# A change to a kernel

A Trainium2 kernel in raw Bass. Each change is traced through the code before it is run; then its result is given, and at the end why.

## The inputs

The reference program's inputs, by name, type and shape:

~~~text
x: float32 [8, 256, 512]
ctx_2048: float32 [8, 256, 512]
mask_Bx1x2048_bf1: bool [8, 1, 512]
mask_1x1xSxS2_fc1: float32 [1, 1, 256, 256]
mask_Bx1xSxS2_ff1: float32 [8, 1, 256, 256]
L0_xattn_Wq: float32 [256, 256]
L0_xattn_bq: float32 [256]
L0_xattn_Wk: float32 [256, 256]
L0_xattn_bk: float32 [256]
L0_xattn_Wv: float32 [256, 256]
L0_xattn_bv: float32 [256]
L1_xattn_ln1_s: float32 [512]
L1_xattn_ln1_b: float32 [512]
L1_xattn_w_qkv: float32 [512, 1536]
L1_xattn_b_qkv: float32 [1536]
L1_xattn_w_ao: float32 [512, 512]
L1_xattn_b_ao: float32 [512]
L1_xattn_ln2_s: float32 [512]
L1_xattn_ln2_b: float32 [512]
L1_xattn_w_q: float32 [512, 512]
L1_xattn_b_q: float32 [512]
L1_xattn_w_kv: float32 [512, 1024]
L1_xattn_b_kv: float32 [1024]
L1_xattn_w_co: float32 [512, 512]
L1_xattn_b_co: float32 [512]
L1_xattn_ln3_s: float32 [512]
L1_xattn_ln3_b: float32 [512]
L1_xattn_w1: float32 [512, 2048]
L1_xattn_b1: float32 [2048]
L1_xattn_w2: float32 [2048, 512]
L1_xattn_b2: float32 [512]
~~~

## The kernel

This version passes the check below. Parts that the changes do not touch are left out, as marked.

~~~python
from contextlib import ExitStack
import numpy as np
import concourse.bass as bass
from concourse import mybir
F32 = mybir.dt.float32
F32R = mybir.dt.float32r
U8 = mybir.dt.uint8
I32 = mybir.dt.int32
ALU = mybir.AluOpType
ACT = mybir.ActivationFunctionType
AX = mybir.AxisListType.X
P = 128
NB = 8
S = 256
D = 512
NH = 16
SB = S // P
DC = D // P
HG = 4
NG = NH // HG
# ... lines 21 to 31 left out
ONE_AT, FAR_AT, FAR_OFF = range(3)
# ... lines 33 to 35 left out
    def __init__(self, sem, per, before=0):
        self.sem, self.per, self.before = sem, per, before
# ... lines 38 to 47 left out
def inverse_root_step(eng, links, part, var, y, u):
# ... lines 49 to 51 left out
    if part == 0:
        linked(eng.tensor_scalar(y.bitcast(I32), var.bitcast(I32), 1, None, ALU.logical_shift_right))
        linked(eng.tensor_scalar(y.bitcast(I32), y.bitcast(I32), -1, ROOT_GUESS, ALU.mult, ALU.add))
    else:
        linked(eng.tensor_tensor(u, y, y, ALU.mult))
        linked(eng.scalar_tensor_tensor(out=u, in0=u, scalar=-0.5, in1=var, op0=ALU.mult, op1=ALU.mult))
        linked(eng.scalar_tensor_tensor(out=var if part == 3 else y, in0=u, scalar=1.5, in1=y, op0=ALU.add, op1=ALU.mult))
def layer0(nc, d, g):
    GROUPS = NB * NG
    PAIRS = GROUPS // 2
    LAG = 13
    RING, PROBS, OUTS = 4, 4, 3
    FINISH = 5
    X, ident, row, moments, ps = g["X"], g["ident"], g["row"], g["moments"], g["ps"]
    z, x_mean, x_var, six, two = g["z0"], g["x_mean"], g["x_var"], g["six"], g["two"]
    SC, ST, VB, MB = 0, 4, 6, 7
    LAST = NB - 1
    def turn_step(w):
        return 1 if w < GROUPS else 2
    def items_at(w, s):
        if s in (3, 6) and w % 2 == 0 and w // 2 + 1 < PAIRS:
            return [("q" if s == 3 else "k", w // 2 + 1, (0, 1))]
        if s == turn_step(w) and 0 <= w - 1 < GROUPS:
            return [("turn", w - 1, (0, 1))]
        if s == 6 and w % 4 == 3 and w + 1 < GROUPS:
            return [("v", (w + 1) // 2, (0, 1))]
        if s == 6 and w % 4 == 1 and w < GROUPS:
            return [("v", w // 4 * 2 + 1, (0, 1))]
        if s == 5 and w == 0:
            return [("v", 0, (0, 1))]
        return []
    head = [("k", 0), ("q", 0)]
    items = head + [x[:2] for w in range(GROUPS + 3) for s in range(8) for x in items_at(w, s) if 0 in x[2]]
    number = {x: n for n, x in enumerate(items)}
    with ExitStack() as ctx:
        def sb(name, shape, dt=F32):
            return ctx.enter_context(nc.sbuf_tensor(name, shape, dt))
        def sem(name):
            return g["whole"].enter_context(nc.semaphore("l0_" + name))
        std_a = sb("std_a", [P, SB, D])
        mean_a = sb("mean_a", [P, SB, D])
# ... lines 93 to 99 stand in the diff
            pass
        w0 = sb("w0", [P, SB, 3 * S])
        c_in = sb("c_in", [P, 2, SB, D])
        m_in = sb("m_in", [P, NB, D], U8)
        far = sb("far", [P, D])
        mask[2] = sb("mask2", [P, D])
        ring = sb("ring", [P, RING, 4, D], F32R)
        q_rows, k_rows = ring[:, :, 0:2, :], ring[:, :, 2:4, :]
        mean_in[0] = sb("mean_in0", [P, SB, D])
        second[0] = sb("second0", [P, SB, D])
        shares_of = sb("shares_of", [P, 2, 2, D], F32R)
        scrap = sb("scrap", [P, D])
        b0 = sb("b0", [P, 2, SB])
        bv0 = sb("bv0", [P, S])
        ident_r = sb("ident_r", [P, P], F32R)
        nmax = sb("nmax", [P, 2, DC, HG])
        wide = sb("wide", [P, DC, P], F32R)
        top = sb("top", [P, 2, D], F32R)
        v = sb("v", [P, DC, NH, 4 * HD0])
        prob = sb("prob", [P, PROBS, 2, D])
# ... lines 120 to 125 stand in the diff
        wide_tops = wide[:, :, 0:2 * HG].rearrange("p j (h e) -> p j h e", e=2)
        s_set = sem("set")
        s_wk, s_wq, s_wv = sem("wk"), sem("wq"), sem("wv")
        s_ident = sem("ident")
        s_first_bits = sem("first_bits")
        s_first_c, s_first_x = sem("first_c"), sem("first_x")
        s_head = {x: sem(f"head_{x[0]}") for x in head}
        s_big = sem("big")
        s_wself = [sem(f"wself{k}") for k in range(3)]
        s_wh, s_wl = sem("w_hi"), sem("w_lo")
        s_xh, s_xl = sem("x_hi"), sem("x_lo")
        s_ch, s_cl = sem("c_hi"), sem("c_lo")
        s_load = [sem(f"load{k}") for k in range(2)]
        s_bits = sem("bits")
        s_zero = sem("zero")
        s_const = sem("const")
        s_one = sem("one")
        s_far_out = sem("far_out")
        s_first_out = {name: sem("first_out_" + name) for name in "qk"}
        s_first_in = [sem(f"first_in{p}") for p in range(2)]
        s_out = {name: sem("rows_" + name) for name in "qk"}
        s_top = [sem(f"top{p}") for p in range(2)]
        s_ring = {name: [sem(f"ring_{name}{k}") for k in range(RING)] for name in "qk"}
        s_score = sem("score")
        s_max = sem("max")
        s_hi = sem("hi")
        s_wide = sem("wide")
        s_st = sem("st")
        s_exp = sem("exp")
# ... lines 155 to 167 left out
        s_mask = sem("mask")
        s_far = sem("far")
        s_masked = sem("masked")
# ... lines 171 to 200 left out
        def regrouped(n, k):
            times, by_pool = (n - k + OUTS) // OUTS, 2 * (GROUPS - 2) // OUTS
# ... lines 203 to 210 left out
        g["gates"] = {
# ... lines 212 to 215 left out
            "turn before last": [(s_free, freed("turn", GROUPS - 2))],
            "last turn": [(s_free, freed("turn", GROUPS - 1))],
            "maxima": [(s_max, 8 * GROUPS)],
            "turned but one": [(s_st, 8 * (GROUPS - 1))],
            "turned scores": [(s_st, 8 * GROUPS)],
            "values out": [(s_vout, 2 * GROUPS)],
            "regroups": [x for k in range(OUTS) for x in regrouped(2 * GROUPS - 1, k)],
            "moments": [(s_fin, FINISH * LAST + 3)],
            "finished": [(s_fin, FINISH * NB)],
        }
    def regroup(eng, n):
        b, G, p = n // (2 * NG), n // 2 % NG, n % 2
        eng.wait_ge(s_vout, n + 1)
        if G == 0 and p == 0 and b >= 2:
            eng.wait_ge(s_fin, FINISH * (b - 2) + 3)
        done = (s_re if n < 2 * (GROUPS - 2) else s_last_re)[n % OUTS]
        for k in range(2):
            head = HG * G + 2 * p + k
            at = HD0 * (head % (NH // 2))
            base = 2 * QD * k
            eng.dma_start(d["sums0"][b % 2, head:head + 1, :], v_out[base + 2 * HD0:base + 2 * HD0 + 1, n % OUTS, :])\
               .then_inc(done, DMA)
            for j, dst in enumerate((mean_in, second)):
                eng.dma_start(dst[b % 2][at:at + HD0, G // 2, :], v_out[base + HD0 * j:base + HD0 * (j + 1), n % OUTS, :])\
                   .then_inc(done, DMA)
    def sync(eng, lead):
        def load(b):
            eng.dma_start(c_in[:, b % 2, :, :], d["ctx"][b].rearrange("(h p) t -> p h t", p=P)).then_inc(s_load[b % 2], DMA)
            eng.dma_start(X[:, b, :, :], d["x"][b].rearrange("(h p) t -> p h t", p=P)).then_inc(s_load[b % 2], DMA)
# ... lines 245 to 249 left out
        def far_out(b):
# ... lines 251 to 257 left out
            constants_out(1, far, s_far_out, 0, RING if b else 1)
        def rows_out(name, m, slots=(0, 1)):
            k, at = "qk".index(name), slice(2 * m % RING + slots[0], 2 * m % RING + slots[-1] + 1)
# ... lines 261 to 269 left out
            for part, row in ((0, 0), (0, 48), (1, 16)) if name == "q" else ((0, 0), (0, 16), (1, 48)):
                eng.dma_start(d["rows0"][k, at].rearrange("s p (i r) t -> (s p i) r t", r=ROWS)[:, row:row + HD0, :],
# ... lines 272 to 278 left out
        def first_rows_in(name, p):
            k = "qk".index(name)
# ... lines 281 to 283 left out
        def rows_in(name, n):
            k = "qk".index(name)
# ... lines 286 to 298 left out
        bits = d["mask0"].rearrange("b o t -> o b t").broadcast_to([P, NB, D])
        eng.dma_start(c_in[:, 0, :, :], d["ctx"][0].rearrange("(h p) t -> p h t", p=P)).then_inc(s_first_c, DMA)
        eng.dma_start(w0[:, :, S:2 * S], d["w0"][:, :, S:2 * S]).then_inc(s_wk, DMA)
        eng.dma_start(X[:, 0, :, :], d["x"][0].rearrange("(h p) t -> p h t", p=P)).then_inc(s_first_x, DMA)
# ... lines 303 to 314 left out
        constants_out(1, far, s_far_out, 1, 2)
# ... lines 316 to 320 left out
        constants_out(1, far, s_far_out, 2, RING)
        eng.dma_start(m_in[:, 1:, :], bits[:, 1:, :]).then_inc(s_bits, DMA)
# ... lines 323 to 340 left out
        for w in range(GROUPS + 3):
# ... lines 342 to 344 left out
            if 0 <= w - 1 < GROUPS:
                tops_in(w - 1)
            if w % NG == 3 and b >= 0 and w < GROUPS:
                shares_back(b)
            if GROUPS <= w < GROUPS + 2:
                regroup(eng, 2 * (w - 2))
            lead(w, False)
            if GROUPS <= w < GROUPS + 2:
                regroup(eng, 2 * (w - 2) + 1)
# ... lines 354 to 364 left out
            if w == GROUPS + 2:
# ... lines 366 to 371 left out
            if w == GROUPS - 2:
# ... lines 373 to 377 left out
    def tensor(eng, lead):
        def item(name, n, parts=(0, 1)):
# ... lines 380 to 390 left out
            if name in "qk":
                col = slice(P * half, P * (half + 1))
                if b == 0:
                    if half == 0 and 0 in parts:
                        eng.wait_ge(s_first_x if name == "q" else s_first_c, DMA)
                    for c in parts:
                        src = X[:, 0, c, :] if name == "q" else c_in[:, 0, c, :]
                        mm = eng.matmul(bank, (wq if name == "q" else wk)[:, c, col], src,
                                        start=(c == 0), stop=(c == SB - 1))
                else:
                    k = "qk".index(name)
# ... lines 402 to 451 left out
        def put_off(w, s):
            return w < GROUPS and 0 < s < 7 and any(x[0] != "turn" for x in items_at(w, s))
# ... lines 454 to 461 left out
        for w in range(GROUPS + 2):
            for s in range(8):
                N = 8 * w + s
                M = N - LAG
                if w < GROUPS:
# ... lines 467 to 475 left out
                if 0 <= M < 8 * GROUPS:
# ... lines 477 to 482 left out
                for m in reversed(kept if not put_off(w, s) else []):
                    if 0 <= m < 8 * GROUPS:
# ... lines 485 to 489 left out
    def vector(eng, lead):
# ... lines 491 to 497 left out
        def low_x(b, c):
            eng.wait_ge(s_xh, b)
            eng.tensor_tensor(x_lo[:, c, :], X[:, b, c, :], x_hi[:, c, :].bitcast(F32), ALU.subtract).then_inc(s_xl, 1)
# ... lines 501 to 504 left out
        def rest_of(name, m):
            k = "qk".index(name)
            eng.wait_ge(s_high[name], m + 1)
            eng.scalar_tensor_tensor(out=shares_of[:, k, 1, :], in0=bank_of(name, m), scalar=b0[:, k, m % 2:m % 2 + 1],
                                     in1=shares_of[:, k, 0, :].bitcast(F32), op0=ALU.add, op1=ALU.subtract)\
               .then_inc(evicted(name, m), 1)
        def maxima(N):
            n, j, p, at = N // 8, N % 4, N % 8 // 4, SC + 2 * (N % 2)
            eng.wait_ge(s_score, N + 1)
            eng.tensor_reduce(nmax[:, n % 2, j, 2 * p:2 * p + 2], ps[:, at:at + 2, :], AX, ALU.max,
                              negate=True).then_inc(s_max, 1)
        def spread_maxima(n):
            eng.wait_ge(s_max, 8 * n + 8)
            if n:
                made(eng, "turn", n - 1)
            else:
                eng.wait_ge(s_zero, 1)
            eng.tensor_copy(wide_tops[:, :, :, 0], nmax[:, n % 2, :, :]).then_inc(s_hi, 1)
            eng.wait_ge(s_hi, n + 1)
            eng.tensor_tensor(wide_tops[:, :, :, 1], nmax[:, n % 2, :, :],
                              wide_tops[:, :, :, 0].bitcast(F32), ALU.subtract).then_inc(s_wide, 1)
        def values(n):
            b, hf = n // 2, n % 2
            made(eng, "v", n)
            if b:
                eng.wait_ge(s_pv, 8 * (NG * (b - 1) + 2 * hf + 2))
            half = slice(NH // 2 * hf, NH // 2 * (hf + 1))
            eng.tensor_tensor(v[:, :, half, 0:HD0],
                              ps[:, MB, :].rearrange("p (c h e) -> p c h e", c=DC, e=HD0),
                              bv0[:, P * hf:P * (hf + 1)].rearrange("p (h e) -> p h e", e=HD0)[:, None, :, :]
                              .broadcast_to([P, DC, NH // 2, HD0]), ALU.add).then_inc(s_free, 1)
# ... lines 536 to 543 stand in the diff
            if b == 0 and h == 0:
                eng.wait_ge(s_const, 6 * DMA)
            eng.tensor_tensor_reduce(scrap[:], X[:, b, h, :], X[:, b, h, :], 1.0, 0.0,
                                     ALU.mult, ALU.add, sums[:, b, 1, h:h + 1]).then_inc(links.sem, 1)
            eng.wait_ge(links.sem, links.after())
        def moments_of_x(b):
            eng.reciprocal(cnt[:, b, 1:2], cnt[:, b, 0:1]).then_inc(links.sem, 1)
            eng.wait_ge(links.sem, links.after())
            eng.tensor_scalar(x_mean[:, b, :], sums[:, b, 0, :], cnt[:, b, 1:2], None, ALU.mult).then_inc(links.sem, 1)
            eng.wait_ge(links.sem, links.after())
            eng.tensor_scalar(x_var[:, b, :], sums[:, b, 1, :], cnt[:, b, 1:2], None, ALU.mult).then_inc(links.sem, 1)
            eng.wait_ge(links.sem, links.after())
            eng.tensor_tensor(sums[:, b, 2, :], x_mean[:, b, :], x_mean[:, b, :], ALU.mult).then_inc(links.sem, 1)
            eng.wait_ge(links.sem, links.after())
            eng.tensor_tensor(x_var[:, b, :], x_var[:, b, :], sums[:, b, 2, :], ALU.subtract).then_inc(links.sem, 1)
            eng.wait_ge(links.sem, links.after())
            eng.tensor_scalar(x_var[:, b, :], x_var[:, b, :], 0.0, EPS, ALU.max, ALU.add).then_inc(s_stat, 1)
        def shares(b):
            eng.wait_ge(s_z, DMA * (b + 1))
            eng.reciprocal(z[:], z[:]).then_inc(s_rz, 1)
        def positive_variance(b):
            eng.wait_ge(s_fin, FINISH * b + 3)
            eng.tensor_scalar(std_a[:], std_a[:], 0.0, None, ALU.max).then_inc(s_relu, 1)
        def normal_x(b):
            eng.wait_ge(s_root, b + 1)
            eng.reciprocal(x_var[:, b, :], x_var[:, b, :]).then_inc(links.sem, 1)
            eng.wait_ge(links.sem, links.after())
            for h in range(SB):
                ins = eng.tensor_scalar(X[:, b, h, :], X[:, b, h, :], x_mean[:, b, h:h + 1], x_var[:, b, h:h + 1],
                                        ALU.subtract, ALU.mult)
# ... lines 574 to 580 stand in the diff
            eng.bn_aggr(two[:], six[:]).then_inc(links.sem, 1)
            eng.wait_ge(links.sem, links.after())
            eng.tensor_scalar(moments[:, b, h, :], two[:], 1.0, None, ALU.mult)
        eng.memset(v[:, :, :, 2 * HD0:4 * HD0], 1.0).then_inc(s_ones, 1)
        eng.wait_ge(s_set, 2 * DMA)
        rest_of("k", 0)
        rest_of("q", 0)
        eng.wait_ge(s_ident, DMA)
        eng.tensor_copy(ident_r[:], ident[:])
        for w in range(GROUPS + 2):
            for s in range(8):
                if w < GROUPS:
                    maxima(8 * w + s)
                if w % 2 == 0 and s in (4, 7) and w // 2 + 1 < PAIRS:
                    rest_of("q" if s == 4 else "k", w // 2 + 1)
                if w == 1 and s in (2, 3):
                    low_weights(s - 2)
                if w % NG == 1 and w // NG + 1 < NB and s in (4, 5):
                    low_x(w // NG + 1, s - 4)
                if w % NG == 1 and w // NG + 1 < NB and s in (6, 7):
                    low_context(w // NG + 1, s - 6)
                if s == 7 and w % 2:
                    for x in items_at(w, 6):
                        values(x[1])
                if (w, s) == (0, 6):
                    values(0)
                if s == 7:
                    if w < GROUPS:
                        spread_maxima(w)
                b = w // NG
                if w % NG == 3 and b < NB:
                    if s in (2, 4):
                        masked_x(b, s // 2 - 1)
                if w % NG == 0 and 0 <= b - 1 < NB:
                    if s in (0, 1):
                        squares_of_x(b - 1, s)
                    if s == 3:
# ... lines 618 to 629 stand in the diff
        def late(run, m):
            if (run, m) == (0, 2):
                shares(LAST)
            if (run, m) == (0, 6):
                all_regrouped(eng, 2 * GROUPS - 1)
                eng.wait_ge(s_rw, NB * SB * DMA)
                late_product(mean_a[:], mean_in[1][:], rz[:], ALU.mult)
            if (run, m) == (0, 7):
                late_product(second[1][:], second[1][:], rz[:], ALU.mult)
            if (run, m) == (0, 9):
                eng.wait_ge(s_msq, NB)
                eng.wait_ge(s_fin, FINISH * LAST + 2)
                late_product(std_a[:], second[1][:], std_a[:], ALU.subtract)
            if (run, m) == (0, 10):
                positive_variance(LAST)
            if (run, m) == (3, 12):
                normal_x(LAST)
            if (run, m) == (4, 9):
                eng.wait_ge(s_xn, NB)
                late_product(X[:, LAST, :, :], X[:, LAST, :, :], std_a[:], ALU.mult)
            if (run, m) == (4, 10):
                eng.wait_ge(s_fin, FINISH * LAST + 4)
                late_product(X[:, LAST, :, :], X[:, LAST, :, :], mean_a[:], ALU.add)
            if run == 4 and m in (11, 12):
                last_mask(LAST, m - 11)
        return late
    def scalar(eng, lead):
        def exponentials(M):
            eng.wait_ge(s_st, M + 1)
            if M >= PROBS:
                eng.wait_ge(s_pv, M - PROBS + 1)
            eng.activation(prob[:, M % PROBS, :, :], ps[:, ST:ST + 2, :], ACT.Exp,
# ... lines 662 to 674 stand in the diff
            made(eng, name, m)
            if m:
                written(eng, name, m - 1)
            eng.activation(shares_of[:, k, 0, :], bank_of(name, m), ACT.Identity, bias=b0[:, k, m % 2:m % 2 + 1])\
               .then_inc(s_high[name], 1)
        def take_turn(n):
            made(eng, "turn", n)
            if n >= 2:
                for p in range(2):
                    eng.wait_ge(s_top[p], 2 * DMA * (n - 1))
            eng.activation(top[0:2 * HG, n % 2, :], ps[0:2 * HG, MB, :], ACT.Copy).then_inc(s_free, 1)
        def take_values(n):
            eng.wait_ge(s_pv, 4 * n + 4)
            if n >= OUTS:
                for done, value in regrouped(n - OUTS, n % OUTS):
                    eng.wait_ge(done, value)
            eng.activation(v_out[:, n % OUTS, :], ps[:, VB, :], ACT.Copy).then_inc(s_vout, 1)
        def high_x(b):
            arrived(eng, b)
            made(eng, "q", 2 * b - 1)
            eng.activation(x_hi[:], X[:, b, :, :], ACT.Copy).then_inc(s_xh, 1)
        def high_context(b):
            made(eng, "k", 2 * b - 1)
            eng.activation(c_hi[:], c_in[:, b % 2, :, :], ACT.Copy).then_inc(s_ch, 1)
        def high_weights(k):
            eng.activation(w_terms[k][0], w0[:, :, S * k:S * (k + 1)], ACT.Copy).then_inc(s_wh, 1)
        def mean_squared(b):
            eng.wait_ge(s_fin, FINISH * b + 1)
            eng.activation(std_a[:], mean_a[:], ACT.Square).then_inc(s_msq, 1)
# ... lines 704 to 708 left out
        eng.dma_start(row[:], d["row"]).then_inc(s_set, DMA)
        eng.dma_start(b0[:], d["b0"]).then_inc(s_set, DMA)
        eng.dma_start(ident[:], d["ident"]).then_inc(s_ident, DMA)
        eng.dma_start(m_in[:, 0:1, :], d["mask0"].rearrange("b o t -> o b t").broadcast_to([P, NB, D])[:, 0:1, :])\
           .then_inc(s_first_bits, DMA)
        eng.wait_ge(s_set, 2 * DMA)
        eng.activation(loaded[:], b0[:, 0, 0:1], ACT.Identity)
        eng.wait_ge(s_zero, 1)
        eng.activation(scrap[:], wide[:].rearrange("p j c -> p (j c)").bitcast(F32), ACT.Identity,
                       bias=row[:, ONE_AT:ONE_AT + 1]).then_inc(s_one, 1)
        masks(0)
        high_of("k", 0)
        high_of("q", 0)
        taken(eng, "q", 0)
        for part, at in ((0, 0), (0, 48), (1, 16)):
            eng.dma_start(d["rows0"][0, 0:1].rearrange("s p (i r) t -> (s p i) r t", r=ROWS)[:, at:at + HD0, :],
                          shares_of[0:ROWS, 0, part, :].bitcast(F32)).then_inc(s_first_out["q"], DMA)
        for w in range(GROUPS + 2):
            b = w // NG
            for s in range(8):
                M = 8 * w + s - LAG
                if w % 2 == 0 and s in (4, 7) and w // 2 + 1 < PAIRS:
                    high_of("q" if s == 4 else "k", w // 2 + 1)
                if 0 <= M < 8 * GROUPS:
                    exponentials(M)
                if s == 0 and w % NG == 2 and b + 1 < NB:
                    masks(b + 1)
                if s in (1, 5) and 0 <= w - 2 < GROUPS:
                    take_values(2 * (w - 2) + s // 4)
                if s == turn_step(w) and 0 <= w - 1 < GROUPS:
                    take_turn(w - 1)
                if w == 1 and s in (0, 1):
                    high_weights(s)
                if w % NG == 1 and b + 1 < NB:
                    if s == 2:
# ... lines 744 to 752 stand in the diff
            if (run, m) == (0, 8):
                mean_squared(LAST)
            if (run, m) == (3, 9):
                roots(LAST)
        return late
    def gpsimd(eng):
        def squares(n):
            taken(eng, "v", n)
            half = slice(NH // 2 * (n % 2), NH // 2 * (n % 2 + 1))
            vv = v[:, :, half, 0:HD0]
            eng.tensor_tensor(v[:, :, half, HD0:2 * HD0], vv, vv, ALU.mult).then_inc(s_sq, 1)
        def by_halves(out, a, b, op):
            for h in range(SB):
                ins = eng.tensor_tensor(out[:, h, :], a[:, h, :], b[:, h, :], op)
            ins.then_inc(s_fin, 1)
        def finish_shares(b, k):
            if k == 0:
                all_regrouped(eng, 2 * NG * b + 2 * NG - 1)
                eng.wait_ge(s_rw, (b + 1) * SB * DMA)
                by_halves(mean_a, mean_in[b % 2], rz, ALU.mult)
            else:
                by_halves(second[b % 2], second[b % 2], rz, ALU.mult)
        def finish_variance(b):
            eng.wait_ge(s_msq, b + 1)
            eng.wait_ge(s_fin, FINISH * b + 2)
            by_halves(std_a, second[b % 2], std_a, ALU.subtract)
        def finish_x(b, k):
            rows = X[:, b, :, :]
            if k == 0:
                eng.wait_ge(s_xn, b + 1)
                by_halves(rows, rows, std_a, ALU.mult)
            else:
                eng.wait_ge(s_fin, FINISH * b + 4)
                by_halves(rows, rows, mean_a, ALU.add)
        eng.memset(wide[:].bitcast(F32), 0.0).then_inc(s_zero, 1)
        eng.wait_ge(s_ones, 1)
        squares(0)
        for w in range(GROUPS):
# ... lines 791 to 812 stand in the diff
def attention(nc, d, g):
    STEPS, UNITS, RUNS = 16, 8, 2 * NB
    X, ident, moments, rstd, ps = g["X"], g["ident"], g["moments"], g["rstd"], g["ps"]
    SC, PT, OB, IB, TB = 0, 2, 4, 7, 6
    SCALE = float(HD1) ** -0.5
    AHEAD = [("q", 0), ("k", 0), ("q", 1), ("k", 1), ("v", 0), ("v", 1)]
    ROLES = ("q", "k", "v", "out")
    TERMS = ((0, 0), (0, 1), (1, 0))
    UNREAD = {(3, 11): 9}
    def item_at(run, m):
        if m == 1 and 0 < run < RUNS:
            return ("k", 1, run)
        if m in (3, 5) and run:
            return ("out", m // 5, run - 1)
        at = {7: ("q", 0), 9: ("k", 0), 11: ("v", 0), 13: ("v", 1), 15: ("q", 1)}
        if m in at and run + 1 < RUNS:
            return at[m] + (run + 1,)
        return None
    G0 = NB * NG
    LOTS = [(None, (0, 0, 5)), (3, (0, 5, 7)), (5, (0, 7, 8), (1, 0, 4)), (9, (1, 4, 8)), (13, (2, 0, 5)),
            (None, (2, 5, 8))]
    FIRST = {2: ((2, 0),), 3: ((2, 1),), 4: ((2, 2),), 5: ((2, 3),), 13: ((3, 0),), 14: ((3, 1),), 15: ((3, 2), (3, 3))}
    CROSS = {1: ((2, 0), (2, 1)), 2: ((2, 2), (2, 3)), 3: ((0, 0), (0, 1)), 5: ((0, 2), (0, 3)),
             6: ((1, 0), (1, 1)), 7: ((1, 2), (1, 3))}
    PLACE = ((0, 1, 2, 3), (1, 2, 0, 3))
    LATER = {9: ((3, 0),), 10: ((3, 1),), 11: ((3, 2),), 12: ((3, 3),)}
    def pieces_at(run, m):
        of = {0: FIRST, NB - 1: CROSS, NB: LATER}.get(run, {})
        return [(1 if run else 0, role, c) for role, c in of.get(m, ())]
    items = [x + (0,) for x in AHEAD] + [item_at(run, m) for run in range(RUNS + 1) for m in range(STEPS)
# ... lines 843 to 845 left out
        def sb(name, shape, dt=F32):
            return ctx.enter_context(nc.sbuf_tensor("at_" + name, shape, dt))
# ... lines 848 to 1006 left out
    def tensor(eng):
# ... lines 1008 to 1040 left out
        def item(name, n, run, parts=(0, 1)):
# ... lines 1042 to 1045 left out
            role, layer = ROLES.index(name), run // NB
# ... lines 1047 to 1109 left out
        def lead(w, s, after):
            step = 8 * (w - G0) + s
            if not after:
                if step == 2:
                    taken(eng, "q", 0, 0)
                return
            if step in (-4, -2):
                turn_x(0, (step + 4) // 2)
            if step == 0:
                gate(eng, "q weights")
            if step == 3:
                gate(eng, "last turn")
                gate(eng, "k weights")
            if step == 9:
                gate(eng, "v weights")
            ahead = [0, 1, 3, 4, 5, 6, 7, 8, 9, 10, 11, 12]
            if step in ahead:
                n, part = divmod(ahead.index(step), 2)
# ... lines 1128 to 1132 left out
        def runs(then):
# ... lines 1134 to 1137 left out
            for run in range(RUNS):
                for m in range(STEPS):
# ... lines 1140 to 1155 left out
                    for part, step in enumerate((m + 1, m)):
                        if step % 2 and item_at(run, step):
                            item(*item_at(run, step), (part,))
# ... lines 1159 to 1172 left out
    def vector(eng):
        links = Links(s_link)
        links.start(0)
        def mask_off(n):
            eng.tensor_scalar(off[:], masks[n % 2][:], 1.0, -OFF, ALU.subtract, ALU.mult).then_inc(s_off, 1)
# ... lines 1178 to 1180 left out
        def maxima(run, m):
            i, j, at = m % 2, m // 2 % 2, STEPS * run + m
            eng.wait_ge(s_score, at + 1)
            eng.scalar_tensor_tensor(out=t[:, i, :, :], in0=ps[:, SC + i, :].rearrange("p (h k) -> p h k", h=2), scalar=-SCALE,
                                     in1=masks[mask_of(run)][:, j, :][:, None, :].broadcast_to([P, 2, S]),
                                     op0=ALU.mult, op1=ALU.mult).then_inc(s_t, 1)
            eng.wait_ge(s_t, at + 1)
            for k in range(2):
                ins = eng.tensor_tensor_reduce(t[:, i, k, :], t[:, i, k, :], off[:, j, :], 1.0, NEVER,
                                               ALU.add, ALU.min, nmax[:, m % 4, k:k + 1])
            ins.then_inc(s_max, 1)
        def variances(n):
            for layer, first, last in LOTS[n][1:]:
                eng.tensor_scalar(rstd[:, layer, first:last, :], moments[:, first:last, :, 1], EPS, None, ALU.add)\
                   .then_inc(links.sem, 1)
                eng.wait_ge(links.sem, links.after())
            inverse_roots(n, 0)
        def inverse_roots(n, part):
            lot = LOTS[n][1:]
            at = slice(SB * (NB * lot[0][0] + lot[0][1]), SB * (NB * lot[-1][0] + lot[-1][2]))
            size = at.stop - at.start
            inverse_root_step(eng, links, part, rstd[:].rearrange("p n b s -> p (n b s)")[:, at], guess[:, 0, 0:size],
                              guess[:, 1, 0:size])
        def layer_norm(run):
            b = run % NB
            for s in range(SB):
                eng.tensor_scalar(xn[:, s, :], X[:, b, s, :], moments[:, b, s, 0:1],
                                  rstd[:, run // NB, b, s:s + 1], ALU.subtract, ALU.mult).then_inc(s_xn, 1)
# ... lines 1209 to 1212 left out
        def residual(run, s):
            made(eng, "out", s, run)
            rows = X[:, run % NB, s, :]
            eng.tensor_tensor(rows, out_bank(run, s), rows, ALU.add).then_inc(s_free, 1)
# ... lines 1217 to 1219 left out
            eng.tensor_tensor(rows, rows, b_rows[run // NB][:, 0, :], ALU.add).then_inc(s_part, 1)
        def statistics(run, s):
            eng.wait_ge(s_part, 2 * run + s + 1)
            eng.bn_stats(six[:], X[:, run % NB, s, :]).then_inc(links.sem, 1)
            eng.wait_ge(links.sem, links.after())
            eng.bn_aggr(moments[:, run % NB, s, :], six[:]).then_inc(links.sem, 1)
            eng.wait_ge(links.sem, links.after())
        def low_x(run, n):
            eng.wait_ge(s_x, 2 * run + n + 1)
            half = slice(2 * n, 2 * n + 2)
            eng.tensor_tensor(x_lo[:, half, :], xn[:, :, S * n:S * (n + 1)], x_hi[:, half, :].bitcast(F32),
                              ALU.subtract).then_inc(s_xlo, 1)
        def low_context(run, n):
            eng.wait_ge(s_chi, 2 * (run - NB) + n + 1)
            half = slice(2 * n, 2 * n + 2)
            eng.tensor_tensor(c_lo[:, half, :], raw_context(run - NB)[:, half, :], c_hi[:, half, :].bitcast(F32),
                              ALU.subtract).then_inc(s_clo, 1)
        def normal(run, G):
            eng.wait_ge(s_taken, NG * run + G + 1)
            eng.wait_ge(s_pv, UNITS * run + 2 * G + 2)
            if NG * run + G >= 2:
                eng.wait_ge(s_hlo, NG * run + G - 1)
            eng.tensor_tensor(h_raw[:, G % 2, :], ps[:, OB + G % 2, 0:S], rz_wide[:], ALU.mult).then_inc(s_norm, 1)
        def low_heads(run, G):
            eng.wait_ge(s_hhi, NG * run + G + 1)
            eng.scalar_tensor_tensor(out=h_lo[:, G, :], in0=h_raw[:, G % 2, :],
                                     scalar=g["b_feat"][:, 4 + run // NB, G:G + 1], in1=h_hi[:, G, :].bitcast(F32),
                                     op0=ALU.add, op1=ALU.subtract).then_inc(s_hlo, 1)
        def low_weights(layer, role, c):
            if layer == 0 and c == 0 and role < 3:
                made(eng, ROLES[role], 1, 0)
            eng.wait_ge(s_whi, 4 * (4 * layer + PLACE[layer][role]) + c + 1)
            eng.tensor_tensor(weights(1, role)[:, c, :], weights(2, role)[:, c, :],
# ... lines 1253 to 1262 stand in the diff
                high_parts(0, "q", 0)
            if step == 3:
                gate(eng, "loads")
                mask_off(0)
            if step == 5:
                high_parts(0, "k", 0)
            if step == 8:
                high_parts(0, "q", 1)
            if step == 9:
                eng.wait_ge(s_turned, 2)
                layer_norm(1)
            if step == 10:
                high_parts(0, "k", 1)
            for n in {11: (0,), 12: (1, 2), 13: (3,)}.get(step, ()):
                for c in range(2):
                    low_weights(0, n // 2, 2 * (n % 2) + c)
        def runs(late, then):
            maxima(0, 0)
            maxima(0, 1)
            for run in range(RUNS):
                for m in range(STEPS):
                    u, T = m // 2, m // 4
                    if m == 2 and run:
                        low_heads(run - 1, 3)
                    if m + 2 < STEPS:
                        maxima(run, m + 2)
                    elif run + 1 < RUNS:
                        if m + 2 == STEPS and run + 1 >= NB:
                            eng.wait_ge(s_max, STEPS * (run + 1))
# ... lines 1292 to 1329 left out
                    for n, of in enumerate(LOTS):
                        if (run, m) == (of[0], 9):
                            variances(n)
                        if run == of[0] and m in (10, 11, 12):
                            inverse_roots(n, m - 9)
# ... lines 1335 to 1352 left out
        def roots():
            last = len(LOTS) - 1
            variances(last)
            for part in range(1, 4):
                inverse_roots(last, part)
        return lead, runs, roots
    def scalar(eng):
        def probabilities(run, m):
            T, j, p = m // 4, m // 2 % 2, m % 2
            eng.wait_ge(s_max, STEPS * run + m + 1)
            for i in range(2):
                ins = eng.activation(prob[:, m % 2, i, :], t[:, p, i, :], ACT.Exp, scale=-1.0,
                                     bias=nmax[:, m % 4, i:i + 1],
                                     accum_out=z[:, T % 2, j, 2 * p + i:2 * p + i + 1])
            ins.then_inc(s_exp, 1)
        def take(name, n, run):
# ... lines 1369 to 1374 left out
            for T in range(2):
                ins = eng.activation(low[:, k, T, :].bitcast(F32), ps[:, IB, S * T:S * (T + 1)], ACT.Identity,
                                     bias=g["b_feat"][:, 2 * layer + k, 2 * n + T:2 * n + T + 1])
            ins.then_inc(s_free, 1)
        def take_x(run, n):
            eng.wait_ge(s_turned, 2 * run + n + 1)
            gb = g["gb"][:, run // NB, :, :]
            for c in range(2 * n, 2 * n + 2):
                for dst in ((x_hi[:, c, :], raw_x(c)) if run else (first_x(c),)):
                    ins = eng.activation(dst, ps[:, TB if run else IB, S * (c % 2):S * (c % 2 + 1)], ACT.Identity,
                                         bias=gb[:, 1, c:c + 1], scale=gb[:, 0, c:c + 1])
            ins.then_inc(s_x, 1)
        def high_context(run, n):
# ... lines 1388 to 1392 left out
            eng.activation(c_hi[:, half, :], raw_context(run - NB)[:, half, :], ACT.Copy).then_inc(s_chi, 1)
        def high_heads(run, G):
# ... lines 1395 to 1399 left out
            eng.activation(h_hi[:, G, :], h_raw[:, G % 2, :], ACT.Identity,
                           bias=g["b_feat"][:, 4 + run // NB, G:G + 1]).then_inc(s_hhi, 1)
        def values(run, n):
# ... lines 1403 to 1405 left out
            eng.activation(v[:, run % 2, n, :], ps[:, IB, :], ACT.Copy).then_inc(s_free, 1)
# ... lines 1407 to 1409 left out
        def high_weights(layer, role, c):
# ... lines 1411 to 1415 left out
            eng.activation(weights(0, role)[:, c, :], weights(2, role)[:, c, :], ACT.Copy).then_inc(s_whi, 1)
        def widen(run, T):
# ... lines 1418 to 1420 left out
            eng.activation(rz_cols[:], rz[:][:, :, :, None].broadcast_to([P, SB, HG, QD]), ACT.Copy).then_inc(s_cols, 1)
        def take_spread(run, T):
# ... lines 1423 to 1425 left out
            eng.activation(rz_wide[:], ps[:, TB, 0:S], ACT.Copy).then_inc(s_taken, 1)
        def lead(w, s):
            step = 8 * (w - G0) + s
            if step == -3:
                gate(eng, "loads")
            if step in (-3, -1):
                take_x(0, (step + 3) // 2)
            if step in (1, 4, 7, 9):
                take(*AHEAD[(1, 4, 7, 9).index(step)], 0)
            if step == 11:
                values(0, 0)
            for n in {8: (0,), 10: (1,), 11: (2, 3)}.get(step, ()):
# ... lines 1438 to 1441 left out
        def runs(late, then):
            values(0, 1)
            probabilities(0, 0)
            for run in range(RUNS):
                for m in range(STEPS):
# ... lines 1447 to 1453 left out
                    if m % 4:
# ... lines 1455 to 1457 left out
                        eng.activation(probT[:, u % 2, 2 * (m % 2):2 * (m % 2) + 2, :, :]
                                       .rearrange("p h c q -> p (h c q)"), ps[:, PT + m % 2, :], ACT.Copy)\
# ... lines 1460 to 1502 left out
def mlp(nc, d, g):
    X, ident, moments, rstd, ps = g["X"], g["ident"], g["moments"], g["rstd"][:, 2, :, :], g["ps"]
# ... lines 1505 to 1511 left out
    with ExitStack() as ctx:
        def sb(name, shape, dt=F32):
            return ctx.enter_context(nc.sbuf_tensor("mlp_" + name, shape, dt))
# ... lines 1515 to 1580 left out
        def place(batch):
            return next((k, unit.index(batch)) for k, unit in enumerate(UNITS) if batch in unit)
        def parts_of_x(unit):
            return (pair_hi, pair_lo) if len(unit) > 1 else (x_hi, x_lo)
        def part_of_x(batch, k):
            unit = UNITS[place(batch)[0]]
            x = parts_of_x(unit)[k]
            return x[:, :, unit.index(batch), :] if len(unit) > 1 else x[:]
# ... lines 1589 to 1594 left out
    def tensor(eng):
# ... lines 1596 to 1660 left out
        def rest():
            for u, unit in enumerate(UNITS):
                first, ahead = u == 0, UNITS[u + 1] if u + 1 < len(UNITS) else ()
                for n in range(products(unit)):
                    if n > 2 or not first:
                        hidden(unit, n, first)
                    if n in TURNS[:len(ahead)]:
                        turn(ahead[TURNS.index(n)], 0, False)
                        turn(ahead[TURNS.index(n)], 1, False)
# ... lines 1670 to 1675 left out
    def scalar(eng):
        def take_x(batch, n, first):
# ... lines 1678 to 1685 left out
            for c in range(2):
                ins = eng.activation(whole_x(batch)[:, 2 * n + c, :], x_bank(batch, n, first)[:, S * c:S * (c + 1)],
                                     ACT.Identity, bias=g["gb"][:, 2, 1, 2 * n + c:2 * n + c + 1],
                                     scale=g["gb"][:, 2, 0, 2 * n + c:2 * n + c + 1])
            ins.then_inc(s_x.sem, 1)
        def high_x(batch):
            eng.wait_ge(s_h.sem, s_h.at(UNITS[place(batch)[0]][0] - 1, NI))
            eng.wait_ge(s_x.sem, s_x.at(batch, 2))
            eng.activation(part_of_x(batch, 0), whole_x(batch), ACT.Copy).then_inc(s_x_hi.sem, 1)
        def high_w1(n):
# ... lines 1696 to 1698 left out
            eng.activation(w1(0, n), share_in(0, n), ACT.Copy).then_inc(s_w1_hi, 1)
        def high_w2(n):
# ... lines 1701 to 1703 left out
            eng.activation(w2(0, n), share_in(1, n), ACT.Copy).then_inc(s_w2_hi, 1)
        def gelu(unit, n, first):
# ... lines 1706 to 1709 left out
            if len(unit) > 1:
                ins = eng.activation(h[:, n % RING, :, :], ps[:, HIDDEN[n % 2], :].rearrange("p (i t) -> p i t", i=2),
                                     ACT.Gelu_apprx_tanh, bias=g["b1"][:, n:n + 1])
            else:
                for i in range(2):
                    ins = eng.activation(h[:, n % RING, i, :], ps[:, HIDDEN[n % 2], S * i:S * (i + 1)],
                                         ACT.Gelu_apprx_tanh, bias=g["b1"][:, 2 * n + i:2 * n + i + 1])
# ... lines 1717 to 1724 left out
        def rest():
            for u, unit in enumerate(UNITS):
                first, ahead = u == 0, UNITS[u + 1] if u + 1 < len(UNITS) else ()
                for n in range(products(unit)):
# ... lines 1729 to 1739 left out
                    if n in TURNS[:len(ahead)]:
                        for k in range(2):
                            take_x(ahead[TURNS.index(n)], k, False)
# ... lines 1743 to 1763 left out
    def vector(eng):
        def layer_norm(batch, first):
# ... lines 1766 to 1770 left out
            for s in range(SB):
                eng.tensor_scalar(xn[:, s, :], X[:, batch, s, :], moments[:, batch, s, 0:1],
                                  rstd[:, batch, s:s + 1], ALU.subtract, ALU.mult).then_inc(s_xn.sem, 1)
# ... lines 1774 to 1805 left out
        def biased(batch):
            for s in range(SB):
                eng.tensor_tensor(X[:, batch, s, :], X[:, batch, s, :], b2[:], ALU.add).then_inc(s_biased.sem, 1)
        def rest(roots):
            for u, unit in enumerate(UNITS):
# ... lines 1811 to 1837 left out
                for j, batch in enumerate(unit):
                    for s in range(SB):
                        eng.wait_ge(s_biased.sem, s_biased.at(batch, s + 1))
                        eng.tensor_tensor(X[:, batch, s, :], ps[:, YB + SB * j + s, :], X[:, batch, s, :], ALU.add)\
# ... lines 1842 to 1845 left out
    def sync(eng):
# ... lines 1847 to 1854 left out
        for batch in range(NB):
            for s in range(SB):
                eng.wait_ge(s_res.sem, s_res.at(batch, s + 1))
                eng.dma_start(d["out"][batch].rearrange("(s p) n -> p s n", p=P)[:, s, :], X[:, batch, s, :])\
# ... lines 1859 to 1861 left out
def build(nc, d):
    with ExitStack() as ctx:
        g = {"whole": ctx}
        g["ps"] = ctx.enter_context(nc.psum_tensor("ps", [P, 8, 512], F32))
        def keep(until, name, shape, dt=F32):
            g[name] = until.enter_context(nc.sbuf_tensor(name, shape, dt))
        keep(ctx, "X", [P, NB, SB, D])
# ... lines 1869 to 1871 left out
        keep(ctx, "row", [P, 3])
# ... lines 1873 to 1926 left out
def kernel(**inputs):
# ... lines 1928 to 1939 left out
    row = np.zeros((P, 3), np.float32)
    row[:, ONE_AT] = np.where(where == 0, 1.0, 0.0)
    row[:, FAR_AT] = np.where(where == 0, FAR, 0.0)
    row[:, FAR_OFF] = np.where(where == 0, -FAR, np.where((where == 1) | (where == 2), 1.0, 0.0))
    arrays = {
# ... lines 1945 to 1947 left out
        "mask0": a["mask_Bx1x2048_bf1"].view(np.uint8),
# ... lines 1949 to 1965 left out
        "row": row,
# ... lines 1967 to 1978 left out
~~~

## The check

Each version is built for the chip and then run in the instruction-level simulator with its race detector on. The run must end, and the outputs must be finite and agree with the reference within bounds. A version can fail by a data race, a semaphore race, a deadlock, NaN or inf, wrong values, a read of memory that it has not written, or a refusal by the build. The simulator fills memory that was never written with NaN and refuses most reads of bytes that still belong to an earlier tile.

## Change 1, to the kernel above

~~~diff
--- before.py
+++ after.py
@@ -93,7 +93,7 @@
         mean_in = [None, sb("mean_in1", [P, SB, D])]
         second = [None, sb("second1", [P, SB, D])]
         rz = sb("rz", [P, SB, D])
-        mask = [None, sb("mask1", [P, D]), None]
+        mask = [None, sb("mask1", [P, D]), None, None]
         v_out = sb("v_out", [P, OUTS, D])
         mask[0] = sb("mask0", [P, D])
         with nc.sbuf_tensor("w_lo0", [P, SB, 3 * S], F32R) as w_lo0:
@@ -120,6 +120,7 @@
         sums = sb("sums", [P, NB, 3, SB])
         cnt = sb("cnt", [P, NB, 2])
         loaded = sb("loaded", [P, 1])
+        mask[3] = sb("mask3", [P, D])
         x_hi, x_lo, c_hi, c_lo, w_hi0 = (g[name + "0"] for name in ("x_hi", "x_lo", "c_hi", "c_lo", "w_hi"))
         w_terms = [[w[:, :, S * k:S * (k + 1)] for w in (w_hi0, w_lo0)] for k in range(2)]
         wq, wk, wv = (w0[:, :, S * k:S * (k + 1)] for k in range(3))
@@ -536,8 +537,8 @@
         def masked_x(b, h):
             if h == 0:
                 made(eng, "q", 2 * b + 1)
-                eng.tensor_reduce(cnt[:, b, 0:1], mask[b % 3][:], AX, ALU.add)
-            eng.tensor_tensor_reduce(X[:, b, h, :], X[:, b, h, :], mask[b % 3][:], 1.0, 0.0, ALU.mult, ALU.add,
+                eng.tensor_reduce(cnt[:, b, 0:1], mask[b % 4][:], AX, ALU.add)
+            eng.tensor_tensor_reduce(X[:, b, h, :], X[:, b, h, :], mask[b % 4][:], 1.0, 0.0, ALU.mult, ALU.add,
                                      sums[:, b, 0, h:h + 1]).then_inc(links.sem, 1)
             eng.wait_ge(links.sem, links.after())
         def squares_of_x(b, h):
@@ -574,7 +575,7 @@
             ins.then_inc(s_xn, 1)
         def last_mask(b, h):
             eng.wait_ge(s_fin, FINISH * (b + 1))
-            eng.tensor_tensor(X[:, b, h, :], X[:, b, h, :], mask[b % 3][:], ALU.mult).then_inc(s_masked, 1)
+            eng.tensor_tensor(X[:, b, h, :], X[:, b, h, :], mask[b % 4][:], ALU.mult).then_inc(s_masked, 1)
             eng.wait_ge(s_masked, SB * b + h + 1)
             eng.bn_stats(six[:], X[:, b, h, :]).then_inc(links.sem, 1)
             eng.wait_ge(links.sem, links.after())
@@ -618,12 +619,14 @@
                         moments_of_x(b - 1)
                 if w % NG == 2 and 0 <= b - 1 < NB and s == 5:
                     shares(b - 1)
-                if w % NG == 0 and 0 <= b - 2 < LAST and s == 2:
+                if w % NG == 0 and 0 <= b - 2 < LAST and s == (5 if w < GROUPS else 3):
                     positive_variance(b - 2)
-                if w % NG == 0 and 0 <= b - 2 < LAST and s == (6 if w < GROUPS else 5):
+                if w % NG == 1 and 0 <= b - 2 < LAST - 1 and s == 7 or (w, s) == (GROUPS, 6):
                     normal_x(b - 2)
-                if w % NG == 1 and 0 <= b - 2 < LAST and s in ((5, 6) if w < GROUPS else (2, 3)):
-                    last_mask(b - 2, (s + 1) % 3)
+                if w % NG == 2 and 0 <= b - 2 < LAST - 1 and s in (6, 7):
+                    last_mask(b - 2, s - 6)
+                if w == GROUPS + 1 and s in (4, 5):
+                    last_mask(b - 2, s - 4)
                 lead(w, s)
         def late_product(out, a, b, op):
             eng.tensor_tensor(out, a, b, op).then_inc(s_fin, 1)
@@ -662,13 +665,13 @@
                            scale=float(HD0) ** -0.5).then_inc(s_exp, 1)
         def masks(b):
             eng.wait_ge(s_bits if b else s_first_bits, DMA)
-            if b >= 3:
-                eng.wait_ge(s_masked, SB * (b - 2))
-            eng.activation(mask[b % 3][:], m_in[:, b, :], ACT.Copy).then_inc(s_mask, 1)
+            if b >= 4:
+                eng.wait_ge(s_masked, SB * (b - 3))
+            eng.activation(mask[b % 4][:], m_in[:, b, :], ACT.Copy).then_inc(s_mask, 1)
             if b:
                 eng.wait_ge(s_far_out, 2 * DMA * (b + 2))
             eng.wait_ge(s_mask, b + 1)
-            eng.activation(far[:], mask[b % 3][:], ACT.Identity, bias=row[:, FAR_OFF:FAR_OFF + 1],
+            eng.activation(far[:], mask[b % 4][:], ACT.Identity, bias=row[:, FAR_OFF:FAR_OFF + 1],
                            scale=row[:, FAR_AT:FAR_AT + 1]).then_inc(s_far, 1)
         def high_of(name, m):
             k = "qk".index(name)
@@ -744,9 +747,9 @@
                         high_x(b + 1)
                     if s == 4:
                         high_context(b + 1)
-                if s == 6 and w % NG == 3 and 0 <= b - 1 < LAST:
-                    mean_squared(b - 1)
-                if s == 3 and w % NG == 0 and 0 <= b - 2 < LAST:
+                if s == 1 and w % NG == 0 and 0 <= b - 2 < LAST:
+                    mean_squared(b - 2)
+                if s == 5 and w % NG == 1 and 0 <= b - 2 < LAST - 1 or (w, s) == (GROUPS, 4):
                     roots(b - 2)
                 lead(w, s)
         def late(run, m):
@@ -791,22 +794,21 @@
             n, b = w - 2, w // NG
             if n >= 0:
                 regroup(eng, 2 * n)
-            if w % NG == 3 and 0 <= b - 1 < LAST:
-                finish_shares(b - 1, 0)
-                finish_shares(b - 1, 1)
-            if n >= 0 and w % NG == 3:
-                regroup(eng, 2 * n + 1)
-            if w % NG == 3 and 0 <= b - 1 < LAST:
-                finish_variance(b - 1)
+            if w % NG == 0 and 0 <= b - 2:
+                finish_variance(b - 2)
             if w % NG == 0 and 0 < b < NB:
                 squares(2 * b)
             if w % NG == 2 and b < NB:
                 squares(2 * b + 1)
-            if n >= 0 and w % NG < 3:
-                regroup(eng, 2 * n + 1)
-            if w % NG == 0 and 0 <= b - 2:
+            if w % NG == 2 and 0 <= b - 2:
                 finish_x(b - 2, 0)
                 finish_x(b - 2, 1)
+            if n >= 0:
+                regroup(eng, 2 * n + 1)
+            if w % NG == 3 and 0 <= b - 1 < LAST:
+                finish_shares(b - 1, 0)
+                finish_shares(b - 1, 1)
+        finish_variance(LAST - 1)
         finish_x(LAST - 1, 0)
         finish_x(LAST - 1, 1)
     return {"sync": sync, "tensor": tensor, "vector": vector, "scalar": scalar, "gpsimd": gpsimd}
@@ -1253,10 +1255,10 @@
                               weights(0, role)[:, c, :].bitcast(F32), ALU.subtract).then_inc(s_wlo, 1)
         def lead(w, s):
             step = 8 * (w - G0) + s
-            if step == -47:
+            if step == -37:
                 variances(0)
-            if step in (-46, -41, -40):
-                inverse_roots(0, (-46, -41, -40).index(step) + 1)
+            if step in (-35, -34, -33):
+                inverse_roots(0, (-35, -34, -33).index(step) + 1)
             if step == -6:
                 layer_norm(0)
             if step == 2:
~~~

### Trace

1. The hunks in order.
 - `mask` becomes a list of four, and `mask3` [128, 512] fp32 is allocated last in layer0 (2048 bytes per partition).
 - `masked_x`, `last_mask` and `masks` index `b % 4` instead of `b % 3`. The wait in `masks` becomes `s_masked >= SB * (b - 3)` for b >= 4.
 - On Vector, `positive_variance`, `normal_x` and `last_mask` move later.
 - On Scalar, `mean_squared` and `roots` move later.
 - On GpSimd, `finish_variance`, `finish_x`, `finish_shares` and `regroup(2n+1)` are reordered, and `finish_variance(LAST - 1)` now follows the loop.
 - In attention's Vector lead, `variances(0)` moves to step -37 and its roots to -35, -34, -33.

2. Does `s_fin` still count in its meaning order? For batch c, GpSimd does `finish_shares(c)` at w = 4c+7, `finish_variance(c)` at 4c+8 and `finish_x(c)` at 4c+10. The next shares come at 4c+11.
 - c = 0: w = 7, 8, 10 give s_fin 1, 2, then 3, then 4, 5. c = 3: w = 19, 20, 22.
 - c = 6: shares at w = 31, then variance and x after the loop, reaching 35. The late batch takes 36 to 40.
 `FINISH * b + k` keeps its meaning.

3. Can the new order deadlock? Middle trip, c = 3.
 - GpSimd at w = 19 issues `regroup(34)` and `regroup(35)`, then waits for the regroups of batch 3 and for `s_rw`. Scalar at (20,1) runs `take_values(36)` and then `mean_squared(3)`, which waits s_fin >= 16, set by GpSimd's w = 19.
 - GpSimd at w = 20 waits vout 37, then `s_msq >= 4`. Both come from Scalar (20,1), in that code order.
 - Vector (20,5) waits s_fin 18. Scalar (21,5) takes the roots. Vector (21,7) waits `s_root`, after `maxima` and `spread_maxima(21)` are already issued. GpSimd at w = 22 waits `s_xn >= 4`, and Vector (22,6),(22,7) waits s_fin 20.
 Every wait points to an earlier place. The body of `roots` and the middle of `tensor` are left out, but no printed wait closes a cycle.

4. Tail, c = 6. Scalar (32,1) squares, the variance follows the GpSimd loop, and Vector (32,3) waits s_fin 33. Then Scalar (32,4), Vector (32,6) and Vector (33,4),(33,5) follow. The precedence of `and ... or (w, s) == (GROUPS, 6)` gives b-2 = 6 there, and no second call arises at w = 33 because 6 < 6 is false. Each batch is treated once.

5. Is the moved `regroup(2n+1)` a semaphore race with `all_regrouped(8c+7)`? Regroup m+3 needs `s_vout >= m+4`, and `take_values(m+3)` first waits for regroup m to be complete. So two regroups on one `s_re[k]` are never in flight together. The `mean_in`/`second` reuse at n = 8b waits s_fin 5(b-2)+3, reached at w = 4b, before w = 4b+2. Nothing breaks here.

6. Are moments of batches 0 to 4 ready for `variances(0)`? `last_mask(4)` now runs at (26,6),(26,7), and step -37 is (27,3). The last `tensor_scalar(moments...)` raises no semaphore, so a later wait on Vector is needed. The Trainium skill warns, on its Vector engine page, that the DRAIN alone does not make a same-engine read-after-write safe. `masked_x(6, 0)` at (27,2) ends with `eng.wait_ge(links.sem, links.after())`, behind the write and before the read. The roots end at -33, and `layer_norm(0)` is at -6.

7. Reuse of a mask slot: `masks(b)` at w = 4b-2 waits `SB * (b - 3)`, that is, `last_mask(b-4)` complete. For b = 4 (w = 14, s = 0) it wants 2, from `last_mask(0)` at (10,7). For b = 7 (w = 26) it wants 8, from `last_mask(3)` at (22,7). With b % 4 the count matches the slot.

8. Which buffer does each late batch now use?
 - Before: b = 7 used `mask[1]`, b = 6 used `mask[0]`, b = 5 used `mask[2]`.
 - After: b = 7 uses `mask[3]`, b = 6 `mask[2]`, b = 5 `mask[1]`, b = 4 `mask[0]`.
 `last_mask(LAST, m - 11)` runs at attention's run 4, m = 11, 12. The suspicion is whether the bytes still belong to layer0 then.

9. Layer0's tensors come from its own `with ExitStack() as ctx`, while attention allocates `"at_" + name` in another. With stack allocation, as the released `w_lo0` scope suggests, attention's tensors lie over layer0's. The printed order shows care about this. `std_a`, `mean_a`, `mean_in1`, `second1`, `rz` and `mask1` come first. They are exactly the operands of `late`: `mean_in[1]`, `second[1]`, `rz`, and 7 % 3 = 1. Next come `v_out` and `mask0`, used at w = 32 and 33, where 6 % 3 = 0. `w0`, `c_in`, `m_in`, `far` and `mask2` lie behind them and were finished near w = 29. `mean_in0` and `second0` are also in the later part.

10. The change takes batches 7 and 6 off those early places. `mask3` stands after `prob`, `sums`, `cnt` and `loaded`, and is read at run 4. `mask2`, behind `far`, is now read at (33,4) and (33,5). The gates printed for attention's leads are `s_free`, `s_max`, `s_st`, `s_vout`, regroups and `s_fin`. None printed waits for `s_masked` of batch 6 or 7, though lines 212 to 215 are left out. No hunk changes an attention gate or allocation.

11. What would meet it? Attention's weight loads start from sync around `if w == GROUPS - 2`, and its Scalar and Vector tensors are written from run 0 on. A write over `mask2` or `mask3` is not ordered with `last_mask(6)` or `last_mask(7)` by any printed wait. If such a write is ordered but early, the mask read at run 4 is another tensor's data and the values are wrong. Attention's addresses (lines 848 onward) are left out, so the overlap is inferred from the allocation order.

12. Space: `mask3` adds 2 KiB. The printed layer0 tensors and X come near 175 KiB, with unseen kept ones besides, so the total cannot be formed.

13. Weighing. The schedule moves, counts and slot reuse hold. The weak place is the lifetime of the mask buffers: batch 7's mask left the region laid out for late use, and batch 6's moved into the recycled region. Attention's writes there would be unordered against `last_mask`, so a data race is the likeliest first report, with wrong values next. A pass remains possible if attention does not reach those bytes or a hidden gate covers them. In that case the riskiest access is `mask[3]` at run 4.

Verdict before the run: it fails with a data race (chance of passing: 36 in 100).

### Result

The version read memory that it had not written, or went out of bounds.

~~~text
RuntimeError: Attempt to read data for sbuf tensor mask2 (id: 42) accessed memory that's potentially conflicting with
  - at_off (line 849, 
~~~

## Trying a fix

Step 10 found it: `mask2`, behind `far`, is read by `last_mask(6)` at (33,4), after `mask_off(0)` at (32,3) writes `at_off` (line 849; the message is cut there). Batches 7 and 6 need the two early places; `mask3` repeats the slip.

~~~diff
--- before.py
+++ after.py
@@ -94,7 +94,7 @@
         second = [None, sb("second1", [P, SB, D])]
         rz = sb("rz", [P, SB, D])
-        mask = [None, sb("mask1", [P, D]), None, None]
+        mask = [None, None, None, sb("mask3", [P, D])]
         v_out = sb("v_out", [P, OUTS, D])
-        mask[0] = sb("mask0", [P, D])
+        mask[2] = sb("mask2", [P, D])
         with nc.sbuf_tensor("w_lo0", [P, SB, 3 * S], F32R) as w_lo0:
             pass
@@ -103,5 +103,5 @@
         m_in = sb("m_in", [P, NB, D], U8)
         far = sb("far", [P, D])
-        mask[2] = sb("mask2", [P, D])
+        mask[0] = sb("mask0", [P, D])
         ring = sb("ring", [P, RING, 4, D], F32R)
         q_rows, k_rows = ring[:, :, 0:2, :], ring[:, :, 2:4, :]
@@ -121,5 +121,5 @@
         cnt = sb("cnt", [P, NB, 2])
         loaded = sb("loaded", [P, 1])
-        mask[3] = sb("mask3", [P, D])
+        mask[1] = sb("mask1", [P, D])
         x_hi, x_lo, c_hi, c_lo, w_hi0 = (g[name + "0"] for name in ("x_hi", "x_lo", "c_hi", "c_lo", "w_hi"))
         w_terms = [[w[:, :, S * k:S * (k + 1)] for w in (w_hi0, w_lo0)] for k in range(2)]
~~~

Batches 7 and 6 regain their early places. The place behind `far` is last read for batch 4 at (26,7), before the kernel's earlier (29,6); the last place for batch 5 at (30,7), before the (31,4) read that the failed run passed. Sizes, total and counts stay. The main risk is a hidden gate: batch 6's early place is now read until (33,5) instead of (33,3), and `second0` is read later. A pass is more likely than not. Chance of passing: 77 in 100.

The patched version passed the check.

Step 10 had only the read of `mask2`; the write of `off` at (32, 3) comes from the message and the printed lead. The pass confirms that the new placement ends the conflict and that batch 6's early place holds until (33, 5); the patched version was not run on a chip. It cures the fault: every mask is read before its bytes are reused, no wait is added, and four slots and the later schedule stay. "`mask3` repeats the slip" rests on attention's left-out addresses, so it was a guess; no run tested that move alone.

## Why change 1 failed

The rule that decides the case is the one that the message reports: the simulator refuses most reads, this one among them, that go under the old name to bytes taken over by another tensor. Before the change, batch 6 used `mask[0]`, allocated before the `w_lo0` scope, and the buffer behind `far` had its last reader, batch 5, at w = 29.

A chip would be harmed too: where the ranges overlap, batch 6 would be multiplied by `off` values instead of its mask (not run).

The trace in hindsight. Steps 8 to 10 found the right buffers, but step 11 did not look for a printed writer. It said attention's Vector tensors are "written from run 0 on". That is false: the lead writes `off` at step 3, inside w = 32, through `mask_off(0)`.

Placing that call beside `if w == GROUPS + 1 and s in (4, 5):` shows write then read on Vector's single in-order queue. With the wait of `normal_x(6)` on `links.sem` at (32, 6) between them, that is an early overwrite, not two unordered accesses. Step 11 named that alternative, yet step 13 ranked a data race first and assumed the ordered case would surface only as wrong values. The check as stated has a refusal of its own for a read of bytes that still belong to an earlier tile. Step 13 also named `mask[3]` at run 4 as the riskiest access, but the reported read is of `mask2`.

Step 10 said that no printed gate waits for `s_masked`; for this pair no such wait could help, since the read comes later in the same code order.

Batch 7 on `mask3` in the late-allocated place would have the same shape if an attention tensor covers that place, which neither the printed lines nor the runs show. The patched version avoids the question by allocating `mask3` early.

To carry over. When a rotation's modulus changes in a kernel whose phases share memory, list which buffer each last batch now uses, where it is allocated, and the first printed write of the next phase before that batch's last read. If that write is ordered before the read, as it is by a wait that covers the write and stands before the read, expect a stale-owner read rather than a race.
